# GpSimd schedule of the softmax-denominator column in a software-pipelined pre-norm decoder layer

A Trainium2 kernel in raw Bass, reviewed for correctness before it was run.

## The reference

~~~python
import numpy as np
import jax
import jax.numpy as jnp
def _softmax(x, axis=-1):
    return jax.nn.softmax(x, axis=axis)
def _gelu(x):
    return jax.nn.gelu(x, approximate=True)
def _silu(x):
    return jax.nn.silu(x)
def _sigmoid(x):
    return jax.nn.sigmoid(x)
def _layernorm(x, axis=-1, eps=1e-05):
    m = jnp.mean(x, axis=axis, keepdims=True)
    v = jnp.var(x, axis=axis, keepdims=True)
    return (x - m) / jnp.sqrt(v + eps)
def _scatter_add(tgt, idx, src, axis=0):
    return tgt.at[idx].add(src)
def _segment_sum(src, seg, n):
    return jax.ops.segment_sum(src, seg, n)
kernel_name = 'mk_decoder_preln_d1_seqx_r8_5a7c8f'
def setup_inputs(seed: int=0):
    np.random.seed(seed)
    _w = jnp.asarray
    def _rec_inputs():
        import jax
        import jax.numpy as jnp
        _rk = jax.random.key(seed)
        x = -0.0003929 + 0.9999 * jax.random.normal(jax.random.fold_in(_rk, 1), (64, 128, 128), jnp.float32)
        _lenS = 128 - jax.random.randint(jax.random.fold_in(_rk, 7), (64,), 0, max(1, 128 // 4) + 1, jnp.int32)
        _lenS2 = 120 - jax.random.randint(jax.random.fold_in(_rk, 8), (64,), 0, max(1, 120 // 4) + 1, jnp.int32)
        _ctx_1024P = jax.random.normal(jax.random.fold_in(_rk, 11), (64, 16, 128), jnp.float32)
        _ctx_1024c = jax.random.dirichlet(jax.random.fold_in(_rk, 511), 0.3 * jnp.ones((16,), jnp.float32), (64, 120))
        _ctx_1024t = jnp.einsum('bsk,bkd->bsd', _ctx_1024c, _ctx_1024P)
        _ctx_1024t = _ctx_1024t * jax.lax.rsqrt(jnp.mean(jnp.square(_ctx_1024t)) + 1e-12) * 0.953939
        ctx_1024 = -1.39393e-06 + 0.999914 * (_ctx_1024t + 0.3 * jax.random.normal(jax.random.fold_in(_rk, 611), (64, 120, 128), jnp.float32))
        _validS = jnp.arange(128)[None, :] < _lenS[:, None]
        _validS2 = jnp.arange(120)[None, :] < _lenS2[:, None]
        _causal = jnp.tril(jnp.ones((128, 128), dtype=bool))
        mask_BxS2_ik0 = jnp.where(jnp.broadcast_to(_validS2[:, :], (64, 120)), 0, 1).astype(jnp.int32)
        return (x, ctx_1024, mask_BxS2_ik0)
    x, ctx_1024, mask_BxS2_ik0 = _rec_inputs()
    def _L0_attn_setup():
        import jax, jax.numpy as jnp
        import numpy as np
        DIM = 128
        B, T = (4, 1024)
        key = jax.random.key(seed)
        ks = jax.random.split(key, 5)
        scale = 1.0 / np.sqrt(DIM)
        x = jax.random.normal(ks[0], (B, T, DIM), dtype=jnp.float32)
        w_in = jax.random.uniform(ks[1], (DIM, DIM), jnp.float32, -scale, scale)
        b_in = jax.random.uniform(ks[2], (DIM,), jnp.float32, -scale, scale)
        a = jnp.zeros((DIM,), jnp.float32)
        b = jnp.ones((DIM,), jnp.float32)
        w_out = jax.random.uniform(ks[3], (DIM, DIM), jnp.float32, -scale, scale)
        b_out = jax.random.uniform(ks[4], (DIM,), jnp.float32, -scale, scale)
        return {'x': x, 'w_in': w_in, 'b_in': b_in, 'a': a, 'b': b, 'w_out': w_out, 'b_out': b_out}
    _L0_attn_all = _L0_attn_setup()
    _L0_attn_in = {k: v for k, v in _L0_attn_all.items() if k in ('w_in', 'b_in', 'a', 'b', 'w_out', 'b_out')}
    del _L0_attn_all
    def _L0_xattn_setup():
        import jax, jax.numpy as jnp
        import numpy as np
        B, P, Q, H = (8, 256, 64, 128)
        key = jax.random.key(seed)
        k1, k2, k3, k4, k5 = jax.random.split(key, 5)
        passage = jax.random.normal(k1, (B, P, H), dtype=jnp.float32)
        question = jax.random.normal(k2, (B, Q, H), dtype=jnp.float32)
        q_mask = jax.random.randint(k3, (B, Q), 0, 2, dtype=jnp.int32)
        bound = 1.0 / np.sqrt(H)
        map_W = jax.random.uniform(k4, (H, H), jnp.float32, -bound, bound)
        map_b = jax.random.uniform(k5, (H,), jnp.float32, -bound, bound)
        return {'passage': passage, 'question': question, 'q_mask': q_mask, 'map_W': map_W, 'map_b': map_b}
    _L0_xattn_all = _L0_xattn_setup()
    _L0_xattn_in = {k: v for k, v in _L0_xattn_all.items() if k in ('map_W', 'map_b')}
    del _L0_xattn_all
    def _L0_ffn_setup():
        import jax, jax.numpy as jnp
        import numpy as np
        CAPACITY_RATIO = 0.75
        key = jax.random.key(seed)
        k1, k2, k3 = jax.random.split(key, 3)
        B, L, D = (4, 1024, 128)
        x = jax.random.normal(k1, (B, L, D), dtype=jnp.float32)
        w_router = jax.random.normal(k2, (D,), dtype=jnp.float32) * 0.02
        w_block = jax.random.normal(k3, (D, D), dtype=jnp.float32) * 0.02
        return {'x': x, 'w_router': w_router, 'w_block': w_block}
    _L0_ffn_all = _L0_ffn_setup()
    _L0_ffn_in = {k: v for k, v in _L0_ffn_all.items() if k in ('w_router', 'w_block')}
    del _L0_ffn_all
    return {'x': x, 'ctx_1024': ctx_1024, 'mask_BxS2_ik0': mask_BxS2_ik0, 'L0_attn_w_in': _L0_attn_in['w_in'], 'L0_attn_b_in': _L0_attn_in['b_in'], 'L0_attn_a': _L0_attn_in['a'], 'L0_attn_b': _L0_attn_in['b'], 'L0_attn_w_out': _L0_attn_in['w_out'], 'L0_attn_b_out': _L0_attn_in['b_out'], 'L0_xattn_map_W': _L0_xattn_in['map_W'], 'L0_xattn_map_b': _L0_xattn_in['map_b'], 'L0_ffn_w_router': _L0_ffn_in['w_router'], 'L0_ffn_w_block': _L0_ffn_in['w_block']}
def reference(x, ctx_1024, mask_BxS2_ik0, L0_attn_w_in, L0_attn_b_in, L0_attn_a, L0_attn_b, L0_attn_w_out, L0_attn_b_out, L0_xattn_map_W, L0_xattn_map_b, L0_ffn_w_router, L0_ffn_w_block):
    import jax
    import jax.numpy as jnp
    def _L0_attn_ref(x, w_in, b_in, a, b, w_out, b_out):
        import jax, jax.numpy as jnp
        import numpy as np
        DIM = 128
        B, T = (4, 1024)
        h = jnp.einsum('btd,ed->bte', x, w_in) + b_in
        A = jax.nn.sigmoid(a)
        def step(state, h_t):
            state = A * state + b * h_t
            return (state, state)
        init = jnp.zeros_like(h[:, 0])
        _, ys = jax.lax.scan(step, init, jnp.swapaxes(h, 0, 1))
        y = jnp.swapaxes(ys, 0, 1)
        return jnp.einsum('btd,ed->bte', y, w_out) + b_out
    def _L0_xattn_ref(passage, question, q_mask, map_W, map_b):
        import jax, jax.numpy as jnp
        import numpy as np
        B, P, Q, H = (8, 256, 64, 128)
        scores = jnp.einsum('bph,bqh->bpq', passage, question)
        mask = q_mask.astype(scores.dtype)[:, None, :]
        a = jax.nn.softmax(scores * mask, axis=-1) * mask
        alpha = a / (jnp.sum(a, axis=-1, keepdims=True) + 1e-13)
        out = jnp.einsum('bpq,bqh->bph', alpha, question)
        return jax.nn.relu(jnp.einsum('bph,oh->bpo', out, map_W) + map_b)
    def _L0_ffn_ref(x, w_router, w_block):
        import jax, jax.numpy as jnp
        import numpy as np
        CAPACITY_RATIO = 0.75
        B, L, D = x.shape
        k = max(1, int(L * CAPACITY_RATIO))
        scores = jnp.einsum('bld,d->bl', x, w_router)
        _, top_idx = jax.lax.top_k(scores, k)
        selected = jnp.take_along_axis(x, top_idx[:, :, None], axis=1)
        processed = jax.nn.gelu(jnp.einsum('bkd,de->bke', selected, w_block))
        batch_idx = jnp.arange(B)[:, None]
        out = x.at[batch_idx, top_idx].set(processed)
        return out
    x = x + _L0_attn_ref(_layernorm(x, axis=-1), L0_attn_w_in, L0_attn_b_in, L0_attn_a, L0_attn_b, L0_attn_w_out, L0_attn_b_out)
    x = x + _L0_xattn_ref(_layernorm(x, axis=-1), ctx_1024, mask_BxS2_ik0, L0_xattn_map_W, L0_xattn_map_b)
    x = x + _L0_ffn_ref(_layernorm(x, axis=-1), L0_ffn_w_router, L0_ffn_w_block)
    return x
_drawn_inputs = setup_inputs
def setup_inputs(seed=0):
    import zlib
    import numpy as np
    out = dict(_drawn_inputs(seed))
    spreads = {'L0_attn_a': (0.0, 0.1), 'L0_attn_b': (1.0, 0.2)}
    factors = {}
    for name, (base, spread) in spreads.items():
        noise = np.random.default_rng([zlib.crc32(name.encode()), seed]).standard_normal(out[name].shape)
        drawn = base * np.exp(spread * noise) if base else spread * noise
        out[name] = jnp.asarray(drawn.astype(out[name].dtype))
    for name, factor in factors.items():
        out[name] = (out[name] * factor).astype(out[name].dtype)
    return out
~~~

## The kernel before

This version deadlocked:

~~~text
DeadlockException: Deadlock detected!
simulate(): machine quiescent with 18 timeline(s) still parked — deadlock:
  core 0 I-1000: parked on DeviceAcquire { device: Engine { engine: DVE, component: WAIT_STAGE }, role: OTHER, parts: DeviceParts { mask: 65535, mode: 0 } }
  core 0 I-1002: parked on DeviceAcquire { device: Engine { engine: DVE, component: WAIT_STAGE }, role: OTHER, parts: DeviceParts { mask: 65535, mode: 0 } }
  core 0 I-1003: parked on DeviceAcquire { device: Engine { engine: DVE, component: WAIT_STAGE }, role: OTHER, parts: DeviceParts { mask: 65535, mode: 0 } }
  core 0 I-1004: parked on DeviceAcquire { device: Engine { engine: DVE, component: WAIT_STAGE }, role: OTHER, parts: DeviceParts { mask: 65535, mode: 0 } }
  core 0 I-1005: parked on DeviceAcquire { device: Engine { engine: DVE, component: WAIT_STAGE }, role: OTHER, parts: DeviceParts { mask: 65535, mode: 0 } }
  core 0 I-1007: parked on DeviceAcquire { device: Engine { engine: DVE, component: WAIT_STAGE }, role: OTHER, parts: DeviceParts { mask: 65535, mode: 0 } }
  core 0 I-1008: parked on DeviceAcquire { device: Engine { engine: DVE, component: WAIT_STAGE }, role: OTHER, parts: DeviceParts { mask: 65535, mode: 0 } }
  core 0 I-1009: parked on DeviceAcquire { device: Engine { engine: DVE, component: WAIT_STAGE }, role: OTHER, parts: DeviceParts { mask: 65535, mode: 0 } }
[cut]
~~~

~~~python
from contextlib import ExitStack
import concourse.bass as bass
from concourse import mybir
F32 = mybir.dt.float32
BF16 = mybir.dt.bfloat16
I32 = mybir.dt.int32
ALU = mybir.AluOpType
ACT = mybir.ActivationFunctionType
AX_X = mybir.AxisListType.X
P = 128
J = 4
U = 2
EPS = 1e-5
TINY = 1e-13
LOWEST = -3.0e38
CAPACITY = 0.75
def decoder_layer(nc: bass.Bass, x, ctx, mask, w_in, b_in, a, b, w_out, b_out, map_W, map_b, w_router, w_block, out):
    B, S, D = x.shape
    Q = ctx.shape[1]
    NG = B // J
    DROP = S - max(1, int(S * CAPACITY))
    ROUNDS = DROP // 8
    assert S == P and D == P and B % (J * U) == 0 and DROP % 8 == 0
    FIRST, LAST = -1, NG + 3
    LOOP0, LOOP1 = 4, NG - 2
    assert (LOOP1 - LOOP0) % U == 0 and LOOP1 - LOOP0 > 0
    x_dram = x.rearrange("(g j) t d -> g t j d", j=J)
    ctx_dram = ctx.rearrange("(g j) q d -> g q j d", j=J)
    out_dram = out.rearrange("(g j) t d -> g t j d", j=2 * J)
    with ExitStack() as stack:
        def sb(name, shape, dt=F32):
            return stack.enter_context(nc.sbuf_tensor(name, shape, dt))
        def ps(name, shape):
            return stack.enter_context(nc.psum_tensor(name, shape, F32))
        def sem(name):
            return stack.enter_context(nc.semaphore(name))
        ident = sb("ident", [P, P])
        flip = sb("flip", [P, P])
        w_nat = sb("w_nat", [P, 4, P])
        w_inT = sb("w_inT", [P, P])
        w_outT = sb("w_outT", [P, P])
        mapWT = sb("mapWT", [P, P])
        blockT = sb("blockT", [P, P + 1])
        cols = sb("cols", [P, 2])
        decay = sb("decay", [P, 2])
        decay_row = sb("decay_row", [P, J, S])
        mapb_all = sb("mapb_all", [P, P])
        eps_col = sb("eps_col", [P, 1])
        mask_int = sb("mask_int", [B, Q], I32)
        mask_nat = sb("mask_nat", [B, Q])
        maskT = sb("maskT", [Q, B])
        mask_tiny = sb("mask_tiny", [Q, B])
        bias_row = sb("bias_row", [65, 3, P])
        bias_rest = sb("bias_rest", [65, 2, P])
        bias_hi = sb("bias_hi", [65, 2, P], BF16)
        bias_mid = sb("bias_mid", [65, 2, P], BF16)
        bias_parts = sb("bias_parts", [65, 2, P], BF16)
        bout_parts = sb("bout_parts", [65, J, P], BF16)
        ones_bf = sb("ones_bf", [65, J * S], BF16)
        x_in = sb("x_in", [P, U, J, D])
        c_in = sb("c_in", [Q, U, J, D])
        c_masked = sb("c_masked", [Q, U, J, D])
        c_maskedT = sb("c_maskedT", [P, U, J, Q])
        xn1 = sb("xn1", [P, U, J, D])
        xn1T = sb("xn1T", [P, U, J, S])
        yT = sb("yT", [P, U, J, S])
        xn2 = sb("xn2", [P, U, J, D])
        xn2T = sb("xn2T", [P, U, J, S])
        probs = sb("probs", [P, U, J, Q])
        probsT = sb("probsT", [Q, U, J, S])
        c_mapped = sb("c_mapped", [Q, U, J, D + 1])
        att = sb("att", [P, U, J, D])
        xn3 = sb("xn3", [P, U, J, D])
        xn3T = sb("xn3T", [P, U, J, S])
        bn1 = sb("bn1", [P, U, J, 6])
        bn2 = sb("bn2", [P, U, J, 6])
        bn3 = sb("bn3", [P, U, J, 6])
        mva = sb("mva", [P, U, 2 * J, 2])
        lna = sb("lna", [P, U, 2 * J])
        ya = sb("ya", [P, U, 2 * J])
        ta = sb("ta", [P, U, 2, 2 * J])
        ra = sb("ra", [P, U, 2 * J])
        na = sb("na", [P, U, 2 * J])
        mvb = sb("mvb", [P, U, J, 2])
        lnb = sb("lnb", [P, U, J])
        yb = sb("yb", [P, U, J])
        tb = sb("tb", [P, U, 2, J])
        rb = sb("rb", [P, U, J])
        nb = sb("nb", [P, U, J])
        negmax = sb("negmax", [P, U, J])
        inv = sb("inv", [P, U, J])
        xs = sb("xs", [P, NG, J, D])
        xn3_all = sb("xn3_all", [P, NG, J, D])
        gate = sb("gate", [P, NG, J, D + 1])
        score = sb("score", [P, B])
        ranked = sb("ranked", [B, S])
        top8 = sb("top8", [B, 8])
        dropped = sb("dropped", [B, S])
        droppedT = sb("droppedT", [P, B])
        tr = [ps("tr0", [P, 512]), ps("tr1", [P, 512])]
        h_ps = ps("h_ps", [P, J, S])
        o_ps = ps("o_ps", [P, J, D])
        s_ps = ps("s_ps", [P, 512])
        m_ps = ps("m_ps", [P, J, D])
        wide = ps("wide", [P, 2, 512])
        s_view = s_ps[:, 0:J * Q].rearrange("p (j q) -> p j q", j=J)
        wide_view = wide[:, :, 0:2 * (D + 1)].rearrange("p h (j n) -> p h j n", j=2)
        ident_made = sem("ident_made")
        w_loaded = sem("w_loaded")
        misc_loaded = sem("misc_loaded")
        setup_dve = sem("setup_dve")
        tanh_done = sem("tanh_done")
        setup_pe = sem("setup_pe")
        setup_copied = sem("setup_copied")
        x_loaded = [sem(f"x_loaded{s}") for s in range(U)]
        c_loaded = [sem(f"c_loaded{s}") for s in range(U)]
        bn1_done = sem("bn1_done")
        bn2_done = sem("bn2_done")
        bn3_done = sem("bn3_done")
        stats_a = sem("stats_a")
        stats_b = sem("stats_b")
        ln_a = sem("ln_a")
        ln_b = sem("ln_b")
        rs_a = sem("rs_a")
        rs_b = sem("rs_b")
        newton_a = sem("newton_a")
        newton_b = sem("newton_b")
        norm_a = sem("norm_a")
        norm_b = sem("norm_b")
        xn1_ready = sem("xn1_ready")
        xn1_turned = sem("xn1_turned")
        xn1T_ready = sem("xn1T_ready")
        h_done = sem("h_done")
        y_ready = sem("y_ready")
        o_done = sem("o_done")
        x1_ready = sem("x1_ready")
        masked_ready = sem("masked_ready")
        den_ready = sem("den_ready")
        masked_turned = sem("masked_turned")
        maskedT_ready = sem("maskedT_ready")
        mapped_done = sem("mapped_done")
        mapped_ready = sem("mapped_ready")
        xn2_scaled = sem("xn2_scaled")
        xn2_ready = sem("xn2_ready")
        xn2_turned = sem("xn2_turned")
        xn2T_ready = sem("xn2T_ready")
        scores_done = sem("scores_done")
        max_ready = sem("max_ready")
        probs_ready = sem("probs_ready")
        probs_turned = sem("probs_turned")
        probsT_ready = sem("probsT_ready")
        att_done = sem("att_done")
        inv_ready = sem("inv_ready")
        att_scaled = sem("att_scaled")
        att_ready = sem("att_ready")
        x2_ready = sem("x2_ready")
        xn3_ready = sem("xn3_ready")
        xn3_turned = sem("xn3_turned")
        xn3T_ready = sem("xn3T_ready")
        xn3_kept = [sem(f"xn3_kept{s}") for s in range(U)]
        g_done = sem("g_done")
        gate_ready = sem("gate_ready")
        score_ready = sem("score_ready")
        score_turned = sem("score_turned")
        rank_step = sem("rank_step")
        dropped_turned = sem("dropped_turned")
        drop_ready = sem("drop_ready")
        gelu_ready = sem("gelu_ready")
        picked = sem("picked")
        summed = sem("summed")
        stored = sem("stored")
        class Step:
            def __init__(self, kk, i):
                self.kk, self.i = kk, i
                self.looped = not isinstance(i, int)
            def has(self, lag):
                return self.looped or 0 <= self.kk - lag < NG
            def slot(self, lag):
                return (self.kk - lag) % U
            def group(self, lag):
                return self.kk - lag + U * self.i
            def upto(self, lag, each=1):
                return each * (self.kk - lag + 1) + (each * U) * self.i
            def landed(self, lag):
                return 16 * ((self.kk - lag) // U + 1) + 16 * self.i
        def run(engine, step):
            for kk in range(FIRST, LOOP0):
                step(Step(kk, 0))
            with engine.Fori(0, (LOOP1 - LOOP0) // U) as i:
                for kk in range(LOOP0, LOOP0 + U):
                    step(Step(kk, i))
            for kk in range(LOOP1, LAST + 1):
                step(Step(kk, 0))
        def reusable(eng, s, lag, signal):
            if s.looped or s.kk - lag >= U:
                eng.wait_ge(signal, s.upto(lag + U))
        def apart(eng, s):
            if s.looped:
                eng.nop(nofuse=True)
        def one_ago(eng, s, lag, signal):
            if s.looped or s.kk - lag >= 1:
                eng.wait_ge(signal, s.upto(lag + 1))
        TURNS = [(2, probs_turned, probsT_ready), (1, xn2_turned, xn2T_ready), (3, xn3_turned, xn3T_ready),
                 (-1, xn1_turned, xn1T_ready), (-1, masked_turned, maskedT_ready)]
        def turn_bank(s, n):
            return tr[(len(TURNS) * s.kk + n) % 2]
        def turn_free(eng, s, n):
            at = len(TURNS) * s.kk + n - 2
            while at >= len(TURNS) * FIRST:
                kk, m = divmod(at, len(TURNS))
                lag, _, copied = TURNS[m]
                if s.looped or 0 <= kk - lag < NG:
                    eng.wait_ge(copied, Step(kk, s.i).upto(lag))
                    return
                at -= 2
        block = stack.enter_context(nc.Block())
        @block.sync
        def _(sp):
            for n, w in enumerate((w_in, w_out, map_W, w_block)):
                sp.dma_start(w_nat[:, n, :], w).then_inc(w_loaded, 16)
            sp.dma_start(cols[:, 0:1], a.rearrange("(d o) -> d o", o=1)).then_inc(misc_loaded, 16)
            sp.dma_start(cols[:, 1:2], b.rearrange("(d o) -> d o", o=1)).then_inc(misc_loaded, 16)
            sp.dma_start(blockT[:, D:D + 1], w_router.rearrange("(d o) -> d o", o=1)).then_inc(misc_loaded, 16)
            sp.dma_start(mask_int[:], mask).then_inc(misc_loaded, 16)
            sp.dma_start(mapb_all[:], map_b.rearrange("(o d) -> o d", o=1).broadcast_to([P, D])).then_inc(misc_loaded, 16)
            for part in range(3):
                for n, v in enumerate((b_in, b, b_out)):
                    sp.dma_start(bias_row[32 * part:32 * part + 1, n, :],
                                 v.rearrange("(o d) -> o d", o=1)).then_inc(misc_loaded, 16)
            def load(s, lag):
                if s.has(lag):
                    g = s.group(lag)
                    reusable(sp, s, lag, x1_ready)
                    sp.dma_start(x_in[:, s.slot(lag)], x_dram[g]).then_inc(x_loaded[s.slot(lag)], 16)
                    reusable(sp, s, lag, masked_ready)
                    sp.dma_start(c_in[:, s.slot(lag)], ctx_dram[g]).then_inc(c_loaded[s.slot(lag)], 16)
            def step(s):
                load(s, -2)
                if s.has(3):
                    g = s.group(3)
                    sp.wait_ge(xn3_ready, s.upto(3))
                    sp.dma_start(xn3_all[:, g], xn3[:, s.slot(3)]).then_inc(xn3_kept[s.slot(3)], 16)
            load(Step(FIRST, 0), -1)
            run(sp, step)
            for n in range(NG // 2):
                sp.wait_ge(summed, n + 1)
                sp.dma_start(out_dram[n], gate[:, 2 * n:2 * n + 2, :, 0:D]).then_inc(stored, 16)
            sp.wait_ge(stored, 16 * (NG // 2))
        @block.gpsimd
        def _(pool):
            nc.gpsimd.memset(ident[:], 0.0).then_inc(ident_made, 1)
            nc.gpsimd.memset(flip[:], 0.0).then_inc(ident_made, 1)
            pool.wait_ge(ident_made, 2)
            nc.gpsimd.affine_select(out=ident[:], in_=ident[:], compare_op=ALU.not_equal, fill=1.0, base=0,
                                    pattern=[[-1, P]], channel_multiplier=1).then_inc(ident_made, 1)
            nc.gpsimd.affine_select(out=flip[:], in_=flip[:], compare_op=ALU.not_equal, fill=1.0, base=1 - P,
                                    pattern=[[1, P]], channel_multiplier=1).then_inc(ident_made, 1)
            def norm2(s, lag):
                g, p = s.group(lag), s.slot(lag)
                pool.wait_ge(norm_b, s.upto(lag))
                reusable(pool, s, lag, xn2_turned)
                nc.gpsimd.tensor_tensor(xn2[:, p], xs[:, g], rb[:, p, :].unsqueeze(2).broadcast_to([P, J, D]),
                                        ALU.mult).then_inc(xn2_scaled, 1)
                pool.wait_ge(xn2_scaled, s.upto(lag))
                nc.gpsimd.tensor_tensor(xn2[:, p], xn2[:, p], nb[:, p, :].unsqueeze(2).broadcast_to([P, J, D]),
                                        ALU.add).then_inc(xn2_ready, 1)
            def mask_context(s, lag):
                g, p = s.group(lag), s.slot(lag)
                mask_cols = maskT[:].rearrange("q (g j) -> q g j", j=J)[:, g]
                tiny_cols = mask_tiny[:].rearrange("q (g j) -> q g j", j=J)[:, g]
                pool.wait_ge(c_loaded[p], s.landed(lag))
                reusable(pool, s, lag, masked_turned)
                nc.gpsimd.tensor_tensor(c_masked[:, p], c_in[:, p], mask_cols.unsqueeze(2).broadcast_to([Q, J, D]),
                                        ALU.mult).then_inc(masked_ready, 1)
                reusable(pool, s, lag, att_done)
                nc.gpsimd.tensor_copy(c_mapped[:, p, :, D], tiny_cols).then_inc(den_ready, 1)
            def norm1(s, lag):
                p = s.slot(lag)
                q = s.kk % U
                pool.wait_ge(norm_a, s.kk - FIRST + 1 + U * s.i)
                reusable(pool, s, lag, xn1_turned)
                apart(pool, s)
                for j in range(J):
                    last = nc.gpsimd.tensor_scalar(xn1[:, p, j], x_in[:, p, j], ra[:, q, j:j + 1], na[:, q, j:j + 1],
                                                   ALU.mult, ALU.add)
                last.then_inc(xn1_ready, 1)
            def add_map_b(s, lag):
                p = s.slot(lag)
                pool.wait_ge(att_scaled, s.upto(lag))
                nc.gpsimd.tensor_tensor(att[:, p], att[:, p], mapb_all[:].unsqueeze(1).broadcast_to([P, J, D]),
                                        ALU.add).then_inc(att_ready, 1)
            def step(s):
                if s.has(1):
                    norm2(s, 1)
                if s.has(-1):
                    mask_context(s, -1)
                    norm1(s, -1)
                if s.has(2):
                    add_map_b(s, 2)
            pool.wait_ge(misc_loaded, 16 * 14)
            pool.wait_ge(setup_copied, 6)
            run(pool, step)
            for n in range(NG // 2):
                pool.wait_ge(picked, n + 1)
                nc.gpsimd.tensor_tensor(gate[:, 2 * n:2 * n + 2, :, 0:D].rearrange("p g j d -> p (g j) d"),
                                        gate[:, 2 * n:2 * n + 2, :, 0:D].rearrange("p g j d -> p (g j) d"),
                                        xs[:, 2 * n:2 * n + 2].rearrange("p g j d -> p (g j) d"), ALU.add).then_inc(summed, 1)
        @block.scalar
        def _(act):
            act.wait_ge(misc_loaded, 16 * 14)
            nc.scalar.activation(decay[:, 0:1], cols[:, 0:1], ACT.Tanh, scale=0.5).then_inc(tanh_done, 1)
            act.wait_ge(setup_dve, 2)
            def first_guess(s, mv, ln, y, stats, ln_sem, rs_sem, count, lo, hi, p):
                act.wait_ge(stats, count)
                nc.scalar.activation(ln[:, p, lo:hi], mv[:, p, lo:hi, 1], ACT.Ln, bias=eps_col[:, 0:1]).then_inc(ln_sem, 1)
                act.wait_ge(ln_sem, count)
                nc.scalar.activation(y[:, p, lo:hi], ln[:, p, lo:hi], ACT.Exp, scale=-0.5).then_inc(rs_sem, 1)
            def copy_turned(s, n, dst):
                lag, turned, copied = TURNS[n]
                rows, used = {0: (Q, att_done), 1: (P, scores_done), 2: (P, g_done), 3: (P, h_done),
                              4: (P, scores_done)}[n]
                width = J * Q if n == 4 else J * S
                act.wait_ge(turned, s.upto(lag))
                reusable(act, s, lag, used)
                if n == 4:
                    reusable(act, s, lag, mapped_done)
                nc.scalar.activation(dst[:, s.slot(lag)].rearrange("p j t -> p (j t)"),
                                     turn_bank(s, n)[0:rows, 0:width], ACT.Copy).then_inc(copied, 1)
            def exponentials(s, lag):
                p = s.slot(lag)
                act.wait_ge(max_ready, s.upto(lag))
                reusable(act, s, lag, probs_turned)
                for j in range(J):
                    last = nc.scalar.activation(probs[:, p, j], s_view[:, j], ACT.Exp, bias=negmax[:, p, j:j + 1])
                last.then_inc(probs_ready, 1)
            def step(s):
                if s.has(2):
                    exponentials(s, 2)
                if s.has(4):
                    act.wait_ge(g_done, s.upto(4))
                    nc.scalar.activation(gate[:, s.group(4)].rearrange("p (h j) n -> p h j n", h=2), wide_view,
                                         ACT.Copy).then_inc(gate_ready, 1)
                if s.has(2):
                    copy_turned(s, 0, probsT)
                if s.has(-1) or s.has(3):
                    lo, hi = (0 if s.has(-1) else J), (2 * J if s.has(3) else J)
                    first_guess(s, mva, lna, ya, stats_a, ln_a, rs_a, s.kk - FIRST + 1 + U * s.i, lo, hi, s.kk % U)
                if s.has(1):
                    copy_turned(s, 1, xn2T)
                if s.has(0):
                    act.wait_ge(mapped_done, s.upto(0))
                    reusable(act, s, 0, att_done)
                    nc.scalar.activation(c_mapped[:, s.slot(0), :, 0:D], m_ps[0:Q], ACT.Copy).then_inc(mapped_ready, 1)
                if s.has(3):
                    p, q, g = s.slot(3), s.kk % U, s.group(3)
                    act.wait_ge(norm_a, s.kk - FIRST + 1 + U * s.i)
                    reusable(act, s, 3, xn3_turned)
                    if s.looped or s.kk - 3 >= U:
                        act.wait_ge(xn3_kept[p], s.landed(3 + U))
                    for j in range(J):
                        last = nc.scalar.activation(xn3[:, p, j], xs[:, g, j], ACT.Identity, bias=na[:, q, J + j:J + j + 1],
                                                    scale=ra[:, q, J + j:J + j + 1])
                    last.then_inc(xn3_ready, 1)
                    copy_turned(s, 2, xn3T)
                if s.has(-1):
                    copy_turned(s, 3, xn1T)
                    copy_turned(s, 4, c_maskedT)
                if s.has(0):
                    first_guess(s, mvb, lnb, yb, stats_b, ln_b, rs_b, s.upto(0), 0, J, s.slot(0))
            run(act, step)
            act.wait_ge(gate_ready, NG)
            for n in range(NG // 2):
                v = gate[:, 2 * n:2 * n + 2, :, 0:D].rearrange("p g j d -> p (g j) d")
                nc.scalar.activation(v, v, ACT.Gelu_apprx_tanh).then_inc(gelu_ready, 1)
        @block.vector
        def _(dve):
            made = [0]
            def made_then_wait(ins):
                made[0] += 1
                ins.then_inc(setup_dve, 1)
                dve.wait_ge(setup_dve, made[0])
            nc.vector.memset(ones_bf[:], 1.0)
            made_then_wait(nc.vector.memset(bias_parts[:], 0.0))
            made_then_wait(nc.vector.memset(eps_col[:], EPS))
            nc.vector.memset(bout_parts[:], 0.0)
            made_then_wait(nc.vector.memset(decay_row[:], 1.0))
            dve.wait_ge(misc_loaded, 16 * 14)
            dve.wait_ge(w_loaded, 16 * 4)
            nc.vector.tensor_scalar(w_nat[:, 0], w_nat[:, 0], cols[:, 1:2], None, ALU.mult)
            made_then_wait(nc.vector.tensor_copy(mask_nat[:], mask_int[:]))
            dve.wait_ge(tanh_done, 1)
            made_then_wait(nc.vector.tensor_scalar(decay[:, 1:2], decay[:, 0:1], 0.5, 0.5, ALU.mult, ALU.add))
            made_then_wait(nc.vector.tensor_scalar(decay_row[:], decay_row[:], decay[:, 1:2], None, ALU.mult))
            nc.vector.memset(decay_row[:, :, 0], 0.0)
            for r in (0, 32, 64):
                row = slice(r, r + 1)
                made_then_wait(nc.vector.tensor_tensor(bias_row[row, 1], bias_row[row, 0], bias_row[row, 1], ALU.mult))
                v = bias_row[row, 1:3]
                made_then_wait(nc.vector.tensor_copy(bias_hi[row], v))
                if r:
                    made_then_wait(nc.vector.tensor_tensor(bias_rest[row], v, bias_hi[row], ALU.subtract))
                    made_then_wait(nc.vector.tensor_copy(bias_mid[row], bias_rest[row]))
                if r == 64:
                    made_then_wait(nc.vector.tensor_tensor(bias_rest[row], bias_rest[row], bias_mid[row], ALU.subtract))
                src = {0: bias_hi, 32: bias_mid, 64: bias_rest}[r]
                nc.vector.tensor_copy(bias_parts[row, 0], src[row, 0])
                made_then_wait(nc.vector.tensor_copy(bout_parts[row], src[row, 1].unsqueeze(1).broadcast_to([1, J, P])))
            for n, dst in enumerate((w_inT, w_outT, mapWT, blockT)):
                dve.wait_ge(setup_pe, n + 1)
                nc.vector.tensor_copy(dst[:, 0:P], tr[n % 2][:, 0:P]).then_inc(setup_copied, 1)
            dve.wait_ge(setup_pe, 5)
            nc.vector.tensor_copy(maskT[:], tr[0][0:Q, 0:B]).then_inc(setup_copied, 1)
            nc.vector.tensor_scalar(mask_tiny[:], tr[0][0:Q, 0:B], TINY, None, ALU.add).then_inc(setup_copied, 1)
            def newton(mv, y, t, r, n, p, lo, hi, chain, count, done):
                var, mean = mv[:, p, lo:hi, 1], mv[:, p, lo:hi, 0]
                y, t0, t1, r, n = y[:, p, lo:hi], t[:, p, 0, lo:hi], t[:, p, 1, lo:hi], r[:, p, lo:hi], n[:, p, lo:hi]
                nc.vector.scalar_tensor_tensor(t0, y, -0.5, y, ALU.mult, ALU.mult).then_inc(chain, 1)
                dve.wait_ge(chain, count + 1)
                nc.vector.scalar_tensor_tensor(t1, var, EPS, t0, ALU.add, ALU.mult).then_inc(chain, 1)
                dve.wait_ge(chain, count + 2)
                nc.vector.scalar_tensor_tensor(r, t1, 1.5, y, ALU.add, ALU.mult).then_inc(chain, 1)
                dve.wait_ge(chain, count + 3)
                nc.vector.scalar_tensor_tensor(n, mean, -1.0, r, ALU.mult, ALU.mult).then_inc(done, 1)
            def statistics(s, lag, src, bn, mv, col0, p, bn_sem, agg_sem):
                q = s.slot(lag)
                apart(dve, s)
                for j in range(J):
                    last = nc.vector.bn_stats(bn[:, q, j], src[:, j])
                last.then_inc(bn_sem, 1)
                dve.wait_ge(bn_sem, s.upto(lag))
                apart(dve, s)
                for j in range(J):
                    last = nc.vector.bn_aggr(mv[:, p, col0 + j], bn[:, q, j])
                if agg_sem is not None:
                    last.then_inc(agg_sem, 1)
            def step(s):
                nth = s.kk - FIRST + U * s.i
                if s.has(1):
                    dve.wait_ge(rs_b, s.upto(1))
                    newton(mvb, yb, tb, rb, nb, s.slot(1), 0, J, newton_b, s.upto(2, 3), norm_b)
                if s.has(2):
                    dve.wait_ge(scores_done, s.upto(2))
                    reusable(dve, s, 2, probs_ready)
                    nc.vector.tensor_reduce(negmax[:, s.slot(2)], s_view, AX_X, ALU.max, negate=True).then_inc(max_ready, 1)
                if s.has(3):
                    g = s.group(3)
                    dve.wait_ge(att_ready, s.upto(3))
                    nc.vector.scalar_tensor_tensor(xs[:, g].rearrange("p j d -> p (j d)"),
                                                   att[:, s.slot(3)].rearrange("p j d -> p (j d)"), 0.0,
                                                   xs[:, g].rearrange("p j d -> p (j d)"), ALU.max,
                                                   ALU.add).then_inc(x2_ready, 1)
                a_last = s.has(3)
                if s.has(-1):
                    dve.wait_ge(x_loaded[s.slot(-1)], s.landed(-1))
                    statistics(s, -1, x_in[:, s.slot(-1)], bn1, mva, 0, s.kk % U, bn1_done, None if a_last else stats_a)
                if s.has(3):
                    dve.wait_ge(x2_ready, s.upto(3))
                    statistics(s, 3, xs[:, s.group(3)], bn3, mva, J, s.kk % U, bn3_done, stats_a)
                if s.has(0):
                    dve.wait_ge(h_done, s.upto(0))
                    reusable(dve, s, 0, o_done)
                    nc.vector.tensor_tensor_scan(yT[:, s.slot(0)].rearrange("p j t -> p (j t)"),
                                                 decay_row[:].rearrange("p j t -> p (j t)"),
                                                 h_ps[:].rearrange("p j t -> p (j t)"), 0.0, ALU.mult,
                                                 ALU.add).then_inc(y_ready, 1)
                if s.has(-1) or s.has(3):
                    lo, hi = (0 if s.has(-1) else J), (2 * J if s.has(3) else J)
                    dve.wait_ge(rs_a, nth + 1)
                    newton(mva, ya, ta, ra, na, s.kk % U, lo, hi, newton_a, 3 * nth, norm_a)
                if s.has(2):
                    p = s.slot(2)
                    dve.wait_ge(att_done, s.upto(2))
                    nc.vector.reciprocal(inv[:, p].rearrange("p (h j) -> p h j", h=2),
                                         wide_view[:, :, :, D]).then_inc(inv_ready, 1)
                    dve.wait_ge(inv_ready, s.upto(2))
                    nc.vector.tensor_tensor(att[:, p].rearrange("p (h j) d -> p h j d", h=2), wide_view[:, :, :, 0:D],
                                            inv[:, p].rearrange("p (h j) -> p h j", h=2).unsqueeze(3)
                                            .broadcast_to([P, 2, 2, D]), ALU.mult).then_inc(att_scaled, 1)
                if s.has(0):
                    g = s.group(0)
                    dve.wait_ge(o_done, s.upto(0))
                    nc.vector.tensor_tensor(xs[:, g], o_ps[:], x_in[:, s.slot(0)], ALU.add).then_inc(x1_ready, 1)
                    dve.wait_ge(x1_ready, s.upto(0))
                    statistics(s, 0, xs[:, g], bn2, mvb, 0, s.slot(0), bn2_done, stats_b)
            run(dve, step)
            dve.wait_ge(gate_ready, NG)
            nc.vector.tensor_copy(score[:].rearrange("p (g j) -> p g j", j=J), gate[:, :, :, D]).then_inc(score_ready, 1)
            dve.wait_ge(score_turned, 1)
            ranks = [0]
            def ranked_then_wait(ins):
                ranks[0] += 1
                ins.then_inc(rank_step, 1)
                dve.wait_ge(rank_step, ranks[0])
            ranked_then_wait(nc.vector.tensor_scalar(ranked[:], tr[0][0:B, 0:S], -1.0, None, ALU.mult))
            for _ in range(ROUNDS):
                ranked_then_wait(nc.vector.max(top8[:], ranked[:]))
                ranked_then_wait(nc.vector.match_replace(ranked[:], top8[:], ranked[:], LOWEST))
            ranked_then_wait(nc.vector.tensor_scalar(dropped[:, ::-1], ranked[:], LOWEST, None, ALU.is_equal))
            dve.wait_ge(dropped_turned, 1)
            ranked_then_wait(nc.vector.tensor_copy(droppedT[:], tr[1][:, 0:B]))
            for n in range(NG // 2):
                dve.wait_ge(gelu_ready, n + 1)
                if n == 0:
                    for q in range(U):
                        dve.wait_ge(xn3_kept[q], 16 * (NG // U))
                b0 = 2 * J * n
                nc.vector.copy_predicated(gate[:, 2 * n:2 * n + 2, :, 0:D].rearrange("p g j d -> p (g j) d"),
                                          droppedT[:, b0:b0 + 2 * J].bitcast(mybir.dt.uint32).unsqueeze(2)
                                          .broadcast_to([P, 2 * J, D]),
                                          xn3_all[:, 2 * n:2 * n + 2].rearrange("p g j d -> p (g j) d")).then_inc(picked, 1)
        @block.tensor
        def _(pe):
            pe.wait_ge(ident_made, 4)
            pe.wait_ge(setup_dve, 4)
            pe.wait_ge(w_loaded, 16 * 4)
            for n in range(4):
                if n >= 2:
                    pe.wait_ge(setup_copied, n - 1)
                nc.tensor.transpose(tr[n % 2][:, 0:P], w_nat[:, n], ident[:]).then_inc(setup_pe, 1)
            pe.wait_ge(setup_copied, 3)
            nc.tensor.transpose(tr[0][0:Q, 0:B], mask_nat[:], ident[0:B, 0:B]).then_inc(setup_pe, 1)
            pe.wait_ge(setup_copied, 6)
            def turn(s, n, src, ready, rows, cols_):
                lag, turned, _ = TURNS[n]
                pe.wait_ge(ready, s.upto(lag))
                turn_free(pe, s, n)
                dst = turn_bank(s, n)
                for j in range(J):
                    last = nc.tensor.transpose(dst[0:cols_, j * rows:(j + 1) * rows], src[0:rows, s.slot(lag), j],
                                               ident[0:rows, 0:rows])
                last.then_inc(turned, 1)
            def input_product(s, lag):
                pe.wait_ge(xn1T_ready, s.upto(lag))
                one_ago(pe, s, lag, y_ready)
                flat = h_ps[:].rearrange("p j t -> p (j t)")
                nc.tensor.matmul(flat, w_inT[:], xn1T[:, s.slot(lag)].rearrange("p j t -> p (j t)"), start=True, stop=False)
                nc.tensor.matmul(flat, bias_parts[:, 0], ones_bf[:], start=False, stop=True).then_inc(h_done, 1)
            def output_product(s, lag):
                pe.wait_ge(y_ready, s.upto(lag))
                one_ago(pe, s, lag, x1_ready)
                flat = o_ps[:].rearrange("p j t -> p (j t)")
                nc.tensor.matmul(flat, ones_bf[:, 0:S], bout_parts[:].rearrange("p j d -> p (j d)"), start=True, stop=False)
                for j in range(J):
                    last = nc.tensor.matmul(o_ps[:, j], yT[:, s.slot(lag), j], w_outT[:], start=False, stop=(j == J - 1))
                last.then_inc(o_done, 1)
            def map_context(s, lag):
                pe.wait_ge(maskedT_ready, s.upto(lag))
                one_ago(pe, s, lag, mapped_ready)
                for j in range(J):
                    last = nc.tensor.matmul(m_ps[0:Q, j], c_maskedT[:, s.slot(lag), j], mapWT[:], start=True, stop=True)
                last.then_inc(mapped_done, 1)
            def scores(s, lag):
                pe.wait_ge(xn2T_ready, s.upto(lag))
                one_ago(pe, s, lag, probs_ready)
                for j in range(J):
                    last = nc.tensor.matmul(s_view[:, j], xn2T[:, s.slot(lag), j], c_maskedT[:, s.slot(lag), j],
                                            start=True, stop=True)
                last.then_inc(scores_done, 1)
            def attend(s, lag):
                pe.wait_ge(probsT_ready, s.upto(lag))
                pe.wait_ge(mapped_ready, s.upto(lag))
                pe.wait_ge(den_ready, s.upto(lag))
                if s.has(lag + 2):
                    pe.wait_ge(gate_ready, s.upto(lag + 2))
                else:
                    one_ago(pe, s, lag, att_scaled)
                for j in range(J):
                    last = nc.tensor.matmul(wide_view[:, j // 2, j % 2], probsT[:, s.slot(lag), j],
                                            c_mapped[:, s.slot(lag), j], start=True, stop=True)
                last.then_inc(att_done, 1)
            def feed_forward(s, lag):
                pe.wait_ge(xn3T_ready, s.upto(lag))
                if s.has(lag - 1):
                    pe.wait_ge(att_scaled, s.upto(lag - 1))
                else:
                    one_ago(pe, s, lag, gate_ready)
                for j in range(J):
                    last = nc.tensor.matmul(wide_view[:, j // 2, j % 2], xn3T[:, s.slot(lag), j], blockT[:],
                                            start=True, stop=True)
                last.then_inc(g_done, 1)
            def step(s):
                if s.has(4):
                    feed_forward(s, 4)
                if s.has(0):
                    input_product(s, 0)
                if s.has(2):
                    turn(s, 0, probs, probs_ready, P, Q)
                if s.has(0):
                    map_context(s, 0)
                if s.has(2):
                    attend(s, 2)
                if s.has(1):
                    turn(s, 1, xn2, xn2_ready, P, D)
                if s.has(0):
                    output_product(s, 0)
                if s.has(1):
                    scores(s, 1)
                if s.has(3):
                    turn(s, 2, xn3, xn3_ready, P, D)
                if s.has(-1):
                    turn(s, 3, xn1, xn1_ready, P, D)
                    turn(s, 4, c_masked, masked_ready, Q, D)
            run(pe, step)
            pe.wait_ge(score_ready, 1)
            nc.tensor.transpose(tr[0][0:B, 0:S], score[:], flip[:]).then_inc(score_turned, 1)
            pe.wait_ge(rank_step, 2 * ROUNDS + 2)
            nc.tensor.transpose(tr[1][:, 0:B], dropped[:], ident[0:B, 0:B]).then_inc(dropped_turned, 1)
INPUTS = ["x", "ctx_1024", "mask_BxS2_ik0", "L0_attn_w_in", "L0_attn_b_in", "L0_attn_a", "L0_attn_b", "L0_attn_w_out",
          "L0_attn_b_out", "L0_xattn_map_W", "L0_xattn_map_b", "L0_ffn_w_router", "L0_ffn_w_block"]
def kernel(**inputs):
    import numpy as np
    import concourse.bacc as bacc
    from concourse.bass_utils import run_bass_kernel_spmd
    nc = bacc.Bacc("TRN2", target_bir_lowering=False, num_devices=1)
    arrays, args = {}, []
    for name in INPUTS:
        array = np.ascontiguousarray(inputs[name])
        arrays[f"in_{name}"] = array
        args.append(nc.dram_tensor(f"in_{name}", array.shape, mybir.dt.from_np(array.dtype), kind="ExternalInput").ap())
    out = nc.dram_tensor("out", inputs["x"].shape, F32, kind="ExternalOutput").ap()
    decoder_layer(nc, *args, out)
    result = run_bass_kernel_spmd(nc, [arrays], core_ids=[0])
    return result.results[0]["out"]
~~~

## The change

The kernel runs a whole decoder layer (gated scan, masked cross-attention, top-k routed feed-forward) for 64 sequences as a five-engine pipeline over 16 groups of four, with hand-placed semaphores. The previous version filled the denominator column of `c_mapped` inside `mask_context`, one step ahead of the group, while it had to wait for an `att_done` that a later step produces. The change moves that fill into its own `sum_column(s, 0)`, at the end of the GpSimd step of the group itself. By then the attention that last read the slot belongs to the same step, and the column is still ready two steps before `attend` reads it.

~~~diff
--- before.py
+++ after.py
@@ -266,15 +266,16 @@
                                         ALU.add).then_inc(xn2_ready, 1)
             def mask_context(s, lag):
                 g, p = s.group(lag), s.slot(lag)
                 mask_cols = maskT[:].rearrange("q (g j) -> q g j", j=J)[:, g]
-                tiny_cols = mask_tiny[:].rearrange("q (g j) -> q g j", j=J)[:, g]
                 pool.wait_ge(c_loaded[p], s.landed(lag))
                 reusable(pool, s, lag, masked_turned)
                 nc.gpsimd.tensor_tensor(c_masked[:, p], c_in[:, p], mask_cols.unsqueeze(2).broadcast_to([Q, J, D]),
                                         ALU.mult).then_inc(masked_ready, 1)
+            def sum_column(s, lag):
+                tiny_cols = mask_tiny[:].rearrange("q (g j) -> q g j", j=J)[:, s.group(lag)]
                 reusable(pool, s, lag, att_done)
-                nc.gpsimd.tensor_copy(c_mapped[:, p, :, D], tiny_cols).then_inc(den_ready, 1)
+                nc.gpsimd.tensor_copy(c_mapped[:, s.slot(lag), :, D], tiny_cols).then_inc(den_ready, 1)
             def norm1(s, lag):
                 p = s.slot(lag)
                 q = s.kk % U
                 pool.wait_ge(norm_a, s.kk - FIRST + 1 + U * s.i)
@@ -296,8 +297,10 @@
                     mask_context(s, -1)
                     norm1(s, -1)
                 if s.has(2):
                     add_map_b(s, 2)
+                if s.has(0):
+                    sum_column(s, 0)
             pool.wait_ge(misc_loaded, 16 * 14)
             pool.wait_ge(setup_copied, 6)
             run(pool, step)
             for n in range(NG // 2):
~~~

## The check

The check is the build for the chip, then a run in the instruction-level simulator with its race detector on. The run must end, and the outputs must be finite and agree with the reference within bounds. The ways it can end:

A. it passes
B. a data race: two accesses to the same memory (SBUF, PSUM or DRAM) that nothing orders, a PSUM bank conflict among them
C. a semaphore race: a wait that different increments can meet, or an increment or clear that is not ordered with a wait and can change what the wait sees
D. deadlock or hang: instructions wait on each other for ever, whether the build finds the cycle, the simulator stops, or the run times out
E. NaN or inf turns up in an output or on the way
F. wrong values: finite, but they differ from the reference by more than the check allows
G. a read of memory that was never written or still holds another tile's data, or an access out of bounds
H. the build refuses the kernel: no space, an operand or instruction that the hardware rules do not allow, or a check of the builder such as low-precision accumulation
I. the chip stops the program with an error

## The review, before the run

**Changed wait.** In `sum_column(s, 0)`, `reusable(pool, s, lag, att_done)` waits for `upto(2)` = kk-1, so groups up to kk-2. PE issues `attend(s, 2)` for group kk-2 in step kk. GpSimd has by then passed `add_map_b`, whose `att_scaled` already implies that `att_done`. The old code asked in step kk for group kk-1, whose attend runs in step kk+1 behind `xn1` of step kk; that cycle is gone.

**`den_ready`.** One increment per group comes in steps 0..15. `attend` waits for kk-1 at step kk, produced in step kk-2. ACT writes columns 0:D and GpSimd writes column D, so the bytes are disjoint. PE waits for both `mapped_ready` and `den_ready`.

**Deadlock, one full step.**
- DVE `newton_b` and max need only step k-1.
- ACT exponentials, then PE `turn` 0, then the `probsT` copy.
- `stats_a`, `rs_a`, `norm_a`, then GpSimd `norm1` and ACT `xn3`.
- Scan needs `h_done`, and `output_product` needs `y_ready`.
- PE issues `scores(1)` before `turn` 4, so ACT's wait for `scores_done` of group k-1 is met.

Steps -1, 0 and 1 and the tail 15..19 also close. At step 19 `feed_forward` takes the `one_ago(gate_ready)` branch for 15, which step 18 supplies.

**Counts.** `stats_a`, `rs_a` and `norm_a` give one per step for -1..18, against waits of kk+2. `newton_a` gives three per step from `3 * nth`. `misc_loaded` is 5 + 9 = 14 transfers. `rank_step` is 1 + 8 + 1 = 10 = `2 * ROUNDS + 2`.

**DMA semaphores.** `x_loaded`, `c_loaded` and `xn3_kept` are one per slot. The next transfer on a slot starts only after the previous landing has been consumed.

**PSUM.** Eight banks are used. The two `tr` banks alternate across steps because five turns is odd, and `turn_free` walks back to the last real user. `wide` alternates under `gate_ready` and `att_scaled`. `h_ps`, `o_ps`, `m_ps` and `s_ps` each wait for their last reader.

**SBUF reuse.** `x_in` waits for `x1_ready`, which follows `norm1` through the transpose, `h_ps` and `o_ps`. `rb`/`nb` rewrites follow `scores_done`. `ra`/`na` rewrites follow `h_done` and `rs_a`. Space is about 175 KiB per partition.

**Numerics that hold.** `mask + TINY` gives Σem + 1e-13·Z, as the reference does after cancelling Z. An all-zero mask gives 0 times a finite reciprocal. The scan resets through `decay_row[:, :, 0] = 0`. The bias split is sound.

**Least trusted place: weight orientation in setup.** All four weights are loaded naturally into `w_nat` and all four are transposed: `for n, dst in enumerate((w_inT, w_outT, mapWT, blockT))`. The reference uses `'btd,ed->bte'` for `w_in` and `w_out` and `'bph,oh->bpo'` for `map_W`; those three need the transpose. The feed-forward is `'bkd,de->bke'`, which contracts the first index of `w_block`.

By the Trainium skill's "TensorE: Matmul & The Clock Gate", a matmul is `lhsT.T @ rhs`, contracting over partitions. With lhsT = `xn3T` [d, t] and rhs = `blockT`, the rhs must hold `w_block[d, e]` with d on partitions. `blockT[:, 0:P]` holds `w_block[e, d]`, so the kernel computes x·W_blockᵀ. Nothing later undoes this.

The size matters. `w_block` is random with spread 0.02, so both products have a standard deviation near 0.02·√128 ≈ 0.23 and are essentially unrelated. After gelu they differ by about 0.15 on the 96 kept rows of 128, against outputs of order 1. That is roughly ten percent, far above fp32 noise. The router column is loaded straight from `w_router`, so the choice of rows stays right.

The fault is also in the earlier version, where the deadlock hid it. The fix is to put `w_block` into `blockT[:, 0:D]` untransposed.

Chances: A 9%, B 6%, C 2%, D 6%, E 2%, F 71%, G 2%, H 1%, I 1%.

Forecast: F

## The result

The version gave wrong values.

~~~text
output 0 (64, 128, 128): relative error 9.632e-02 (under 2e-2 is asked for); farthest at (38, 65, 57): -0.1587783396244049 for 0.9012894630432129
~~~

## The repair

A later version passed the same check. Against the failing version:

~~~diff
--- before.py
+++ after.py
@@ -36,11 +36,11 @@
             return stack.enter_context(nc.semaphore(name))
         ident = sb("ident", [P, P])
         flip = sb("flip", [P, P])
-        w_nat = sb("w_nat", [P, 4, P])
+        w_nat = sb("w_nat", [P, 3, P])
         w_inT = sb("w_inT", [P, P])
         w_outT = sb("w_outT", [P, P])
         mapWT = sb("mapWT", [P, P])
-        blockT = sb("blockT", [P, P + 1])
+        block_in = sb("block_in", [P, P + 1])
         cols = sb("cols", [P, 2])
         decay = sb("decay", [P, 2])
         decay_row = sb("decay_row", [P, J, S])
@@ -216,11 +216,12 @@
         block = stack.enter_context(nc.Block())
         @block.sync
         def _(sp):
-            for n, w in enumerate((w_in, w_out, map_W, w_block)):
+            for n, w in enumerate((w_in, w_out, map_W)):
                 sp.dma_start(w_nat[:, n, :], w).then_inc(w_loaded, 16)
+            sp.dma_start(block_in[:, 0:D], w_block).then_inc(w_loaded, 16)
             sp.dma_start(cols[:, 0:1], a.rearrange("(d o) -> d o", o=1)).then_inc(misc_loaded, 16)
             sp.dma_start(cols[:, 1:2], b.rearrange("(d o) -> d o", o=1)).then_inc(misc_loaded, 16)
-            sp.dma_start(blockT[:, D:D + 1], w_router.rearrange("(d o) -> d o", o=1)).then_inc(misc_loaded, 16)
+            sp.dma_start(block_in[:, D:D + 1], w_router.rearrange("(d o) -> d o", o=1)).then_inc(misc_loaded, 16)
             sp.dma_start(mask_int[:], mask).then_inc(misc_loaded, 16)
             sp.dma_start(mapb_all[:], map_b.rearrange("(o d) -> o d", o=1).broadcast_to([P, D])).then_inc(misc_loaded, 16)
             for part in range(3):
@@ -301,7 +302,7 @@
                 if s.has(0):
                     sum_column(s, 0)
             pool.wait_ge(misc_loaded, 16 * 14)
-            pool.wait_ge(setup_copied, 6)
+            pool.wait_ge(setup_copied, 5)
             run(pool, step)
             for n in range(NG // 2):
                 pool.wait_ge(picked, n + 1)
@@ -313,6 +314,7 @@
             act.wait_ge(misc_loaded, 16 * 14)
             nc.scalar.activation(decay[:, 0:1], cols[:, 0:1], ACT.Tanh, scale=0.5).then_inc(tanh_done, 1)
             act.wait_ge(setup_dve, 2)
+            nc.scalar.preload_act_table_set("natural_log_exp_and_others")
             def first_guess(s, mv, ln, y, stats, ln_sem, rs_sem, count, lo, hi, p):
                 act.wait_ge(stats, count)
                 nc.scalar.activation(ln[:, p, lo:hi], mv[:, p, lo:hi, 1], ACT.Ln, bias=eps_col[:, 0:1]).then_inc(ln_sem, 1)
@@ -408,12 +410,12 @@
                 src = {0: bias_hi, 32: bias_mid, 64: bias_rest}[r]
                 nc.vector.tensor_copy(bias_parts[row, 0], src[row, 0])
                 made_then_wait(nc.vector.tensor_copy(bout_parts[row], src[row, 1].unsqueeze(1).broadcast_to([1, J, P])))
-            for n, dst in enumerate((w_inT, w_outT, mapWT, blockT)):
+            for n, dst in enumerate((w_inT, w_outT, mapWT)):
                 dve.wait_ge(setup_pe, n + 1)
                 nc.vector.tensor_copy(dst[:, 0:P], tr[n % 2][:, 0:P]).then_inc(setup_copied, 1)
-            dve.wait_ge(setup_pe, 5)
-            nc.vector.tensor_copy(maskT[:], tr[0][0:Q, 0:B]).then_inc(setup_copied, 1)
-            nc.vector.tensor_scalar(mask_tiny[:], tr[0][0:Q, 0:B], TINY, None, ALU.add).then_inc(setup_copied, 1)
+            dve.wait_ge(setup_pe, 4)
+            nc.vector.tensor_copy(maskT[:], tr[1][0:Q, 0:B]).then_inc(setup_copied, 1)
+            nc.vector.tensor_scalar(mask_tiny[:], tr[1][0:Q, 0:B], TINY, None, ALU.add).then_inc(setup_copied, 1)
             def newton(mv, y, t, r, n, p, lo, hi, chain, count, done):
                 var, mean = mv[:, p, lo:hi, 1], mv[:, p, lo:hi, 0]
                 y, t0, t1, r, n = y[:, p, lo:hi], t[:, p, 0, lo:hi], t[:, p, 1, lo:hi], r[:, p, lo:hi], n[:, p, lo:hi]
@@ -516,13 +518,13 @@
             pe.wait_ge(ident_made, 4)
             pe.wait_ge(setup_dve, 4)
             pe.wait_ge(w_loaded, 16 * 4)
-            for n in range(4):
+            for n in range(3):
                 if n >= 2:
                     pe.wait_ge(setup_copied, n - 1)
                 nc.tensor.transpose(tr[n % 2][:, 0:P], w_nat[:, n], ident[:]).then_inc(setup_pe, 1)
-            pe.wait_ge(setup_copied, 3)
-            nc.tensor.transpose(tr[0][0:Q, 0:B], mask_nat[:], ident[0:B, 0:B]).then_inc(setup_pe, 1)
-            pe.wait_ge(setup_copied, 6)
+            pe.wait_ge(setup_copied, 2)
+            nc.tensor.transpose(tr[1][0:Q, 0:B], mask_nat[:], ident[0:B, 0:B]).then_inc(setup_pe, 1)
+            pe.wait_ge(setup_copied, 5)
             def turn(s, n, src, ready, rows, cols_):
                 lag, turned, _ = TURNS[n]
                 pe.wait_ge(ready, s.upto(lag))
@@ -578,7 +580,7 @@
                 else:
                     one_ago(pe, s, lag, gate_ready)
                 for j in range(J):
-                    last = nc.tensor.matmul(wide_view[:, j // 2, j % 2], xn3T[:, s.slot(lag), j], blockT[:],
+                    last = nc.tensor.matmul(wide_view[:, j // 2, j % 2], xn3T[:, s.slot(lag), j], block_in[:],
                                             start=True, stop=True)
                 last.then_inc(g_done, 1)
             def step(s):
~~~

## Which parts matter

Each of these was run through the same check:

- the repair without its part at lines 39 to 39 (from `w_nat = sb("w_nat", [P, 4, P])`) of the failing version: passed the check
- only the part of the repair at lines 39 to 39 (from `w_nat = sb("w_nat", [P, 4, P])`) of the failing version: was refused by the build ("IndexError: index 3 for dimension 1 is out of range [0, 3) for [128, 3, 128]. Note bass does not support negative indexing. /   line 624, in kernel: decoder_layer(nc, *args, out) /   line 217, in decoder_layer: @block.sync")
- only the part of the repair at lines 316 to 416 (from `def first_guess(s, mv, ln, y, stats, ln_sem, rs_sem, count, lo, hi, p)`) of the failing version: deadlocked ("DeadlockException: Deadlock detected! / simulate(): machine quiescent with 29 timeline(s) still parked — deadlock: /   core 0 I-1637: parked on SemWait { wait: SyncWait { sync_type: semaphore, id: 106, ant_name: Some("setup_copied"), wait_mode: sem_ge_imm, wait_value: Some(6), wait_reg: None }, receive_overhead_ns: 12 }")
- only the part of the repair at lines 519 to 519 (from `for n in range(4):`) of the failing version: deadlocked ("DeadlockException: Deadlock detected! / simulate(): machine quiescent with 29 timeline(s) still parked — deadlock: /   core 0 I-1636: parked on SemWait { wait: SyncWait { sync_type: semaphore, id: 106, ant_name: Some("setup_copied"), wait_mode: sem_ge_imm, wait_value: Some(6), wait_reg: None }, receive_overhead_ns: 12 }")
- the repair without its part at lines 304 to 304 (from `pool.wait_ge(setup_copied, 6)`) of the failing version: deadlocked ("DeadlockException: Deadlock detected! / simulate(): machine quiescent with 66 timeline(s) still parked — deadlock: /   core 0 I-1636: parked on DeviceAcquire { device: Engine { engine: PE, component: WAIT_STAGE }, role: OTHER, parts: DeviceParts { mask: 65535, mode: 0 } }")
- the repair without its part at lines 519 to 519 (from `for n in range(4):`) of the failing version: was refused by the build ("IndexError: index 3 for dimension 1 is out of range [0, 3) for [128, 3, 128]. Note bass does not support negative indexing. /   line 626, in kernel: decoder_layer(nc, *args, out) /   line 516, in decoder_layer: @block.tensor")

## Why

**The fault.** The feed-forward multiplies by the transpose of `w_block`. Setup loads all four weights in natural layout, `for n, w in enumerate((w_in, w_out, map_W, w_block))`. PE transposes all four, and DVE copies them out with `for n, dst in enumerate((w_inT, w_outT, mapWT, blockT))`.

Three of them need the turn: the reference contracts the second index of `w_in` and `w_out` (`'btd,ed->bte'`) and of `map_W` (`'bph,oh->bpo'`). The fourth does not: `'bkd,de->bke'` contracts the first index of `w_block`.

In `feed_forward`, the stationary `xn3T` has d on its partitions and `blockT[:]` is the moving operand. A matmul sums over partitions, so row d of `blockT` should hold `w_block[d, :]`. It holds `w_block[:, d]`. No later step undoes this.

**The size.** `w_block` has spread 0.02, so a product over 128 normalised terms has a spread near 0.02·√128 ≈ 0.23. The right and wrong products are almost independent. After gelu each spreads about 0.117, so they differ by about 0.165 on 96 of 128 rows, or 0.143 over all rows. The output has an rms of roughly 1.45, because each dropped row adds its own normalised row to `x`. The ratio is about 0.1, if the tool's figure is a ratio of norms; it printed 9.632e-02.

**What cures it.** `sp.dma_start(block_in[:, 0:D], w_block)` puts d on partitions as loaded, and `feed_forward` reads `block_in[:]`. The `w_loaded` total stays at four transfers. This corrects the arithmetic rather than silencing the check.

**What must follow.** With three weight turns, `setup_pe` ends at 4 instead of 5 and `setup_copied` at 5 instead of 6. The mask turn moves to `tr[1]`, whose previous user is the second weight, so PE waits for 2 copies instead of 3. The part runs show the coupling:
- Leaving `pool.wait_ge(setup_copied, 6)` in the repair deadlocks, since only 5 arrive.
- Applying only the part at lines 316 to 416 leaves PE and GpSimd waiting for 6, and DVE sends 5.
- Applying only `range(3)` stops DVE at `dve.wait_ge(setup_pe, 5)` after PE's fourth increment. PE's next wait is for 6 on `setup_copied`, and DVE has sent 4.
- Keeping `range(4)` in the repair indexes past the three-wide `w_nat`, and the build refuses it.

**What is unrelated.** The repair passes without shrinking `w_nat`, so that line only saves space. `preload_act_table_set` has no bearing on the orientation, but it shares a part with the DVE edits and no run separates it.

The `sum_column` move is kept unchanged in the passing version, so it is not the cause. The transposition was already in the earlier version, which deadlocked before any output could be compared.

**Not settled.** No run changes the orientation alone. A smaller repair would keep every count and copy `w_nat[:, 3]` into `blockT[:, 0:P]` in place of the turned tile (not run).

## On a chip

The orientation fault would give the same kind of finite, wrong feed-forward result on a chip, and nothing in it raises an error. This rests on the code and on the Trainium skill's "TensorE: Matmul & The Clock Gate", which states that a matmul computes `lhsT.T @ rhs`. No chip run is shown.

## The review in hindsight

The review was right in letter and cause. The deciding step was to set each einsum of the reference beside the setup loop: three contract the weight's second index, while `'bkd,de->bke'` contracts the first. It looked past the changed lines into setup, which the deadlock had kept from being checked. It then sized the error before settling on F: "roughly ten percent", against the 9.632e-02 printed.

The repair it offered, "put `w_block` into `blockT[:, 0:D]` untransposed", is right but brief. It did not say that dropping a turn, as the later version does, also changes the totals of `setup_pe` and `setup_copied` and the bank of the mask turn. Three of the part runs, in which those counts did not move together, deadlocked. The lines `pool.wait_ge(setup_copied, 6)` and `dve.wait_ge(setup_pe, 5)` show the dependence before any run.

## What to carry to other kernels

When several weights go through one shared transpose loop, compare each one's index string in the reference with the axis that lies on partitions in its matmul. A square weight in the wrong orientation passes every shape check and can give finite wrong numbers.

When a deadlock is removed, review the whole kernel again, since its results may never have been compared. When an item leaves a counted loop, recompute every wait on that loop's semaphores on every engine.
